# Filler matrix products on the tensor engine during the first pass of score maxima

A Trainium2 kernel in raw Bass, reviewed for correctness before it was run.

## The reference

~~~python
import numpy as np
import jax
import jax.numpy as jnp
def _softmax(x, axis=-1):
    return jax.nn.softmax(x, axis=axis)
def _gelu(x):
    return jax.nn.gelu(x, approximate=True)
def _silu(x):
    return jax.nn.silu(x)
def _sigmoid(x):
    return jax.nn.sigmoid(x)
def _layernorm(x, axis=-1, eps=1e-05):
    m = jnp.mean(x, axis=axis, keepdims=True)
    v = jnp.var(x, axis=axis, keepdims=True)
    return (x - m) / jnp.sqrt(v + eps)
def _scatter_add(tgt, idx, src, axis=0):
    return tgt.at[idx].add(src)
def _segment_sum(src, seg, n):
    return jax.ops.segment_sum(src, seg, n)
kernel_name = 'mk_prb_d1_jaxref_r8_b80a78'
def setup_inputs(seed: int=0):
    np.random.seed(seed)
    _w = jnp.asarray
    def _L0_attn_setup():
        import jax, jax.numpy as jnp
        import numpy as np
        B, N, D_IN, D_OUT = (4, 256, 128, 128)
        key = jax.random.key(seed)
        k = jax.random.split(key, 6)
        x = jax.random.normal(k[0], (B, N, D_IN), dtype=jnp.float32)
        sc_in = 1.0 / np.sqrt(D_IN)
        sc_out = 1.0 / np.sqrt(D_OUT)
        W_spin = jax.random.uniform(k[1], (D_OUT, D_IN), jnp.float32, -sc_in, sc_in)
        b_spin = jax.random.uniform(k[2], (D_OUT,), jnp.float32, -sc_in, sc_in)
        W_global = jax.random.uniform(k[3], (D_OUT, D_OUT), jnp.float32, -sc_out, sc_out)
        W_J = jax.random.uniform(k[4], (D_OUT, D_OUT), jnp.float32, -sc_out, sc_out)
        beta = jnp.ones((1,), dtype=jnp.float32)
        return {'x': x, 'W_spin': W_spin, 'b_spin': b_spin, 'W_global': W_global, 'W_J': W_J, 'beta': beta}
    _L0_attn_in = _L0_attn_setup()
    def _L0_ffn_setup():
        import jax, jax.numpy as jnp
        import numpy as np
        B, S, H = (1, 128, 128)
        E = 128
        NEXP = 16
        TOPK = 2
        ALPHA = 1.702
        LIMIT = 7.0
        def _moe_forward(x, Wg, bg, Wgu, bgu, Wd, bd):
            b, s, h = x.shape
            xt = x.reshape(-1, h)
            logits = xt @ Wg.T + bg
            top_vals, top_idx = jax.lax.top_k(logits, TOPK)
            rw = jax.nn.softmax(top_vals.astype(jnp.float32), axis=-1).astype(xt.dtype)
            onehot = jax.nn.one_hot(top_idx, NEXP, dtype=xt.dtype)
            cw = jnp.einsum('tk,tke->te', rw, onehot)
            gu = jnp.einsum('th,ehf->tef', xt, Wgu) + bgu[None]
            gate = gu[..., ::2]
            up = gu[..., 1::2]
            gate = jnp.minimum(gate, LIMIT)
            up = jnp.clip(up, -LIMIT, LIMIT)
            glu = gate * jax.nn.sigmoid(gate * ALPHA)
            gated = (up + 1.0) * glu
            out_e = jnp.einsum('tef,efh->teh', gated, Wd) + bd[None]
            out = jnp.einsum('teh,te->th', out_e, cw)
            return out.reshape(b, s, h)
        key = jax.random.key(seed)
        ks = jax.random.split(key, 8)
        hidden_states = jax.random.normal(ks[0], (B, S, H), dtype=jnp.float32)
        Wg = jax.random.normal(ks[1], (NEXP, H), dtype=jnp.float32) / np.sqrt(H)
        bg = jax.random.normal(ks[2], (NEXP,), dtype=jnp.float32) * 0.01
        Wgu = jax.random.normal(ks[3], (NEXP, H, 2 * E), dtype=jnp.float32) / np.sqrt(H)
        bgu = jax.random.normal(ks[4], (NEXP, 2 * E), dtype=jnp.float32) * 0.01
        Wd = jax.random.normal(ks[5], (NEXP, E, H), dtype=jnp.float32) / np.sqrt(E)
        bd = jax.random.normal(ks[6], (NEXP, H), dtype=jnp.float32) * 0.01
        return {'hidden_states': hidden_states, 'Wg': Wg, 'bg': bg, 'Wgu': Wgu, 'bgu': bgu, 'Wd': Wd, 'bd': bd}
    _L0_ffn_in = _L0_ffn_setup()
    _d = {'L0_attn_x': _L0_attn_in['x'], 'L0_attn_W_spin': _L0_attn_in['W_spin'], 'L0_attn_b_spin': _L0_attn_in['b_spin'], 'L0_attn_W_global': _L0_attn_in['W_global'], 'L0_attn_W_J': _L0_attn_in['W_J'], 'L0_attn_beta': _L0_attn_in['beta'], 'L0_ffn_Wg': _L0_ffn_in['Wg'], 'L0_ffn_bg': _L0_ffn_in['bg'], 'L0_ffn_Wgu': _L0_ffn_in['Wgu'], 'L0_ffn_bgu': _L0_ffn_in['bgu'], 'L0_ffn_Wd': _L0_ffn_in['Wd'], 'L0_ffn_bd': _L0_ffn_in['bd']}
    _x0 = _d['L0_attn_x']
    _d['L0_attn_x'] = jax.random.normal(jax.random.fold_in(jax.random.key(seed), 1), (2, 2048, 128), dtype=_x0.dtype)
    del _x0
    return _d
def reference(L0_attn_x, L0_attn_W_spin, L0_attn_b_spin, L0_attn_W_global, L0_attn_W_J, L0_attn_beta, L0_ffn_Wg, L0_ffn_bg, L0_ffn_Wgu, L0_ffn_bgu, L0_ffn_Wd, L0_ffn_bd):
    def _L0_attn_ref(x, W_spin, b_spin, W_global, W_J, beta):
        import jax, jax.numpy as jnp
        import numpy as np
        B, N, D_IN, D_OUT = (4, 256, 128, 128)
        s = jnp.einsum('bni,oi->bno', x, W_spin) + b_spin
        mean_field = jnp.mean(s, axis=1, keepdims=True)
        global_influence = jnp.einsum('bmd,od->bmo', mean_field, W_global)
        energy_fields = jnp.einsum('bnd,od->bno', s, W_J)
        scale = 1.0 / jnp.sqrt(jnp.float32(s.shape[2]))
        scores = jnp.einsum('bnd,bmd->bnm', energy_fields, s) * scale
        affinities = jax.nn.softmax(scores, axis=-1)
        local_field = jnp.einsum('bnm,bmd->bnd', affinities, s)
        return jnp.tanh(beta * (s + global_influence + local_field))
    def _L0_ffn_ref(hidden_states, Wg, bg, Wgu, bgu, Wd, bd):
        import jax, jax.numpy as jnp
        import numpy as np
        B, S, H = (1, 128, 128)
        E = 128
        NEXP = 16
        TOPK = 2
        ALPHA = 1.702
        LIMIT = 7.0
        def _moe_forward(x, Wg, bg, Wgu, bgu, Wd, bd):
            b, s, h = x.shape
            xt = x.reshape(-1, h)
            logits = xt @ Wg.T + bg
            top_vals, top_idx = jax.lax.top_k(logits, TOPK)
            rw = jax.nn.softmax(top_vals.astype(jnp.float32), axis=-1).astype(xt.dtype)
            onehot = jax.nn.one_hot(top_idx, NEXP, dtype=xt.dtype)
            cw = jnp.einsum('tk,tke->te', rw, onehot)
            gu = jnp.einsum('th,ehf->tef', xt, Wgu) + bgu[None]
            gate = gu[..., ::2]
            up = gu[..., 1::2]
            gate = jnp.minimum(gate, LIMIT)
            up = jnp.clip(up, -LIMIT, LIMIT)
            glu = gate * jax.nn.sigmoid(gate * ALPHA)
            gated = (up + 1.0) * glu
            out_e = jnp.einsum('tef,efh->teh', gated, Wd) + bd[None]
            out = jnp.einsum('teh,te->th', out_e, cw)
            return out.reshape(b, s, h)
        return _moe_forward(hidden_states, Wg, bg, Wgu, bgu, Wd, bd)
    x = L0_attn_x
    xn = _layernorm(x, axis=-1)
    x = x + _L0_attn_ref(xn, L0_attn_W_spin, L0_attn_b_spin, L0_attn_W_global, L0_attn_W_J, L0_attn_beta) + _L0_ffn_ref(xn, L0_ffn_Wg, L0_ffn_bg, L0_ffn_Wgu, L0_ffn_bgu, L0_ffn_Wd, L0_ffn_bd)
    return x
_drawn_inputs = setup_inputs
def setup_inputs(seed=0):
    import zlib
    import numpy as np
    out = dict(_drawn_inputs(seed))
    spreads = {}
    factors = {'L0_attn_W_global': 2.949, 'L0_attn_W_J': 5.979, 'L0_ffn_bgu': 8.0, 'L0_ffn_bd': 8.0}
    for name, (base, spread) in spreads.items():
        noise = np.random.default_rng([zlib.crc32(name.encode()), seed]).standard_normal(out[name].shape)
        drawn = base * np.exp(spread * noise) if base else spread * noise
        out[name] = jnp.asarray(drawn.astype(out[name].dtype))
    for name, factor in factors.items():
        out[name] = (out[name] * factor).astype(out[name].dtype)
    return out
~~~

## The kernel before

This version passed the check below.

Parts that the change does not touch are left out, as marked.

~~~python
from contextlib import ExitStack
import concourse.bass as bass
from concourse import mybir
F32 = mybir.dt.float32
F32R = mybir.dt.float32r
BF16 = mybir.dt.bfloat16
U32 = mybir.dt.uint32
I32 = mybir.dt.int32
ALU = mybir.AluOpType
ACT = mybir.ActivationFunctionType
AX = mybir.AxisListType
P = 128
EPS = 1e-5
LIMIT = 7.0
ALPHA = 1.702
def build(nc, x, W_spin, b_spin, W_global, W_J, beta, Wg, bg, Wgu, bgu, Wd, bd, out):
    NB, N, D = x.shape
    NE, _, F2 = Wgu.shape
    F = F2 // 2
    assert D == P and F == P and N == 2048 and NB == 2 and NE == 16
    TB = N // P
    NT = NB * TB
    CB = TB // 4
    NCH = NT // 4
    NSB = NCH
    STEPS = NSB * TB
    NSLOT_TILES = 2 * NT + NE
    NG = NSLOT_TILES // 4
    WC = F2 + D
    AC = D + NE
    SCALE = 1.0 / float(D) ** 0.5
    BIG = 3.0e38
    LAG = 2
    RING = 4
    MOE_AT = 5 * TB - 4
    x_v = x.rearrange("b (p t) d -> b p t d", p=P)
    out_v = out.rearrange("b (p t) d -> b p t d", p=P)
    slots_x = nc.dram_tensor("slots_x", [NSLOT_TILES * P, D], F32, kind="Internal").ap()
    slots_y = nc.dram_tensor("slots_y", [NSLOT_TILES * P, 2 * D], F32, kind="Internal").ap()
    b_d = nc.dram_tensor("b_d", [NE, 2 * D], F32, kind="Internal").ap()
    b_slots = nc.dram_tensor("b_slots", [2, NSLOT_TILES * D], F32, kind="Internal").ap()
    eid_d = nc.dram_tensor("eid_d", [NSLOT_TILES, 1], I32, kind="Internal").ap()
    slots_x_v = slots_x.rearrange("(s p) d -> p s d", p=P)
    slots_y_v = slots_y.rearrange("(s p) d -> p s d", p=P)
    with ExitStack() as ctx:
        def sb(name, shape, dt=F32):
            return ctx.enter_context(nc.sbuf_tensor(name, shape, dt))
        def over(*groups):
            for group in groups[:-1]:
                with ExitStack() as turn:
                    yield [turn.enter_context(nc.sbuf_tensor(*t)) for t in group]
            yield [sb(*t) for t in groups[-1]]
        def sem(name):
            return ctx.enter_context(nc.semaphore(name))
# ... lines 55 to 76 left out
        th = sb("th", [P, 512])
        ident = sb("ident", [P, P])
        onesr = sb("onesr", [P, P], F32R)
        tri = sb("tri", [P, P], BF16)
# ... lines 81 to 85 left out
        AE = sb("AE", [P, NB, D + 2])
# ... lines 87 to 116 left out
        MASK = bufs[6].rearrange("p (e t) -> p e t", e=NE)
# ... lines 118 to 124 left out
        PS = ctx.enter_context(nc.psum_tensor("PS", [P, 8, 512], F32))
        S = PS[:, 0:3]
        E = PS[:, 3]
        MX = PS[:, 4:6]
        O = PS[:, 6:8]
        T = MX
# ... lines 131 to 137 left out
        xn_ready = [sem(f"xn_ready{c}") for c in range(NCH)]
        folded, turned_w, w_out = sem("folded"), sem("turned_w"), sem("w_out")
        w_cut, bend_fill, bend_out = sem("w_cut"), sem("bend_fill"), sem("bend_out")
        h_fill, h_out, h_cut = sem("h_fill"), sem("h_out"), sem("h_cut")
# ... lines 142 to 168 left out
        TURN_AT = {1 + 2 * i: 4 + i for i in range(4)}
        SPIN_AT = {4 + h: [(1, h)] for h in range(8)}
        GLOBAL_AT = {12: 0, 14: 1}
        COUNT_AT = {16: 0, 17: 1}
        ROW_HI_AT = {32 + c: c for c in range(CB)}
        ROW_LO_AT = {44 + c: c for c in range(CB)}
        WEIGHT_HI_AT = {20 + 2 * n: n for n in range(NE)}
        WEIGHT_LO_AT = {**{28 + n: (n,) for n in range(4)}, **{40 + n: (n,) for n in range(4, 8)},
# ... lines 177 to 325 left out
        def _(pool):
            g = nc.gpsimd
            g.memset(ident[:], 0.0).then_inc(consts, 1)
            g.memset(epsc[:], EPS).then_inc(consts, 1)
            g.memset(bend[:, 0:1], 0.0).then_inc(consts, 1)
            pool.wait_ge(consts, 3)
            g.affine_select(out=ident[:], in_=ident[:], compare_op=ALU.not_equal, fill=1.0, base=0,
                            pattern=[[-1, P]], channel_multiplier=1).then_inc(consts, 1)
            g.memset(tri[:], 1.0).then_inc(consts, 1)
            pool.wait_ge(consts, 5)
            g.affine_select(out=tri[:], in_=tri[:], compare_op=ALU.is_gt, fill=0.0, base=0,
                            pattern=[[1, P]], channel_multiplier=-1).then_inc(consts, 1)
            g.memset(onesb[:], 1.0).then_inc(consts, 1)
            g.memset(onesr[:].bitcast(F32), 1.0).then_inc(consts, 1)
            g.iota(iot[:], [[1, NSLOT_TILES]], base=0, channel_multiplier=0).then_inc(consts, 1)
            g.memset(xs[:, 0], 0.0).then_inc(consts, 1)
            g.memset(nmz[:], 0.0).then_inc(consts, 1)
            g.memset(AE[:, :, D:D + 2], 0.0).then_inc(consts, 1)
            pool.wait_ge(consts, 12)
            g.memset(AE[0:1, :, D:D + 1], 1.0).then_inc(consts, 1)
            g.memset(nhalf[:], -0.5).then_inc(consts, 1)
            g.memset(wb[:].bitcast(F32), 0.0).then_inc(wb_clear, 1)
            g.iota(pidx[:], [[0, 1]], base=0, channel_multiplier=1).then_inc(route_consts, 1)
            def rows_hi(c):
                g.tensor_copy(rows[c // CB][:, 0, 4 * (c % CB):4 * (c % CB) + 4], xn[:, 4 * c:4 * c + 4]).then_inc(row_h[c // CB], 1)
            def rows_lo(c):
                b, t = c // CB, 4 * (c % CB)
                g.tensor_tensor(rows[b][:, 1, t:t + 4], xn[:, 4 * c:4 * c + 4], rows[b][:, 0, t:t + 4].bitcast(F32),
                                ALU.subtract).then_inc(row_l[b], 1)
            def rows_of(c):
                rows_hi(c)
                pool.wait_ge(row_h[0], c + 1)
                rows_lo(c)
            def scales(c):
                n, q = c - CB, slice(4 * c, 4 * c + 4)
                pool.wait_ge(dev_in, c + 1)
                g.tensor_scalar(mv[:, q, 1], mv[:, q, 1], EPS, None, ALU.add).then_inc(var_up, 1)
                g.tensor_scalar(mv[:, q, 0], mv[:, q, 0], -1.0, None, ALU.mult).then_inc(var_up, 1)
                pool.wait_ge(var_up, 2 * n + 2)
                g.tensor_tensor(rstd[:, q], mv[:, q, 1], nhalf[:], ALU.pow).then_inc(root, 1)
                pool.wait_ge(root, n + 1)
                g.tensor_tensor(shift[:, q], mv[:, q, 0], rstd[:, q], ALU.mult).then_inc(scale_ready, 1)
            for c in range(CB):
                pool.wait_ge(xn_ready[c], 1)
            pool.wait_ge(consts, 14)
            rows_of(0)
            rows_of(1)
            scales(4)
            rows_of(2)
            rows_of(3)
            def fold(k):
                q = slice(k * NE // 4, (k + 1) * NE // 4)
                g.tensor_tensor(w_f[:, q, 0:F2], w_f[:, q, 0:F2], wgu0[:, q], ALU.subtract).then_inc(wfold, 1)
            scales(5)
            pool.wait_ge(ld_e, 32)
            pool.wait_ge(ld_e0, 16)
            fold(0)
            fold(1)
            for c in range(6, NCH):
                scales(c)
                if c >= 6:
                    pool.wait_ge(scale_ready, c - CB + 1)
                    for t in range(4 * c, 4 * c + 4):
                        ins = g.tensor_scalar(xn[:, t, 1:D], xn[:, t, 1:D], rstd[:, t:t + 1], shift[:, t:t + 1], ALU.mult, ALU.add)
                    ins.then_inc(xn_ready[c], 1)
            pool.wait_ge(xn_ready[NCH - 1], 1)
            fold(2)
            fold(3)
            pool.wait_ge(wfold, 4)
            g.memset(MASK, 1.0).then_inc(route_consts, 1)
            g.tensor_scalar(rev, iot[:, 0:NE], -1.0, float(NE), ALU.mult, ALU.add).then_inc(route_consts, 1)
            g.tensor_scalar(j128, iot[:, 0:NT], float(P), None, ALU.mult).then_inc(route_consts, 1)
            pool.wait_ge(route_consts, 2)
            g.memset(MASK[:, :, 0:1], 0.0).then_inc(route_consts, 1)
            flat, half = [P, NE, NT], [P, TB, NE]
            oh3 = ohb.rearrange("p (t e) -> p t e", t=NT)
            for b in range(NB):
                tb = slice(b * TB, b * TB + TB)
                for c in range(2):
                    pool.wait_ge(route_dve, 3 * b + c + 1)
                    g.tensor_tensor(KEY[:, tb], KEY[:, tb], bc(rev, half, 1), ALU.mult).then_inc(route_pool, 1)
                if b:
                    pool.wait_ge(exp_dlt, 1)
                    g.tensor_scalar(mk[:, 7], mk[:, 5], 1.0, None, ALU.add).then_inc(share, 1)
                pool.wait_ge(route_dve, 3 * b + 3)
                g.tensor_tensor(oh3[:, tb], OH1[:, tb], OH2[:, tb], ALU.add).then_inc(oh_ready, 1)
            pool.wait_ge(share, 2)
            g.tensor_tensor(w12[:, 1], w12[:, 0], mk[:, 5], ALU.mult).then_inc(share, 1)
            INC_E, TOT_E = (w.rearrange("p (e t) -> p e t", e=NE) for w in (bufs[4], bufs[3]))
            pool.wait_ge(route_dve, 7)
            g.tensor_tensor(INC_E, INC_E, TOT_E, ALU.subtract).then_inc(route_pool, 1)
            pool.wait_ge(route_dve, 8)
            pool.wait_ge(route_pool, 5)
            g.tensor_tensor(INC_E, INC_E, bc(small[:, 4], flat, 2), ALU.add).then_inc(route_pool, 1)
            pool.wait_ge(route_dve, 9)
            g.tensor_tensor(KEY, OH1, RANK, ALU.mult).then_inc(route_pool, 1)
            g.tensor_tensor(TOT, OH2, RANK, ALU.mult).then_inc(route_pool, 1)
            pool.wait_ge(zeroed, 16)
            pool.wait_ge(s_hi, s_no["T", NCH - 1] + 1)
            for c in range(2):
                if c:
                    pool.wait_ge(eid_ready, 1)
                    pool.wait_ge(bd_kept, 16)
                    pool.indirect_dma_start(b_rows[:].rearrange("t s n -> t (s n)").bitcast(F32), None, b_d,
                                            bass.IndirectOffsetOnAxis(ap=eid_u[0:NSLOT_TILES], axis=0)).then_inc(b_found, 16)
                    pool.wait_ge(route_done, 1)
                    g.memset(rows[1][:, 0, :, 0:1].bitcast(F32), 1.0)
                    g.memset(rows[1][:, 1, :, 0:1].bitcast(F32), 0.0).then_inc(row_c, 1)
                pool.wait_ge(routed, c + 1)
                pool.wait_ge(share, 3)
                for q in range(4):
                    if c:
                        pool.wait_ge(scat[0][q], 16 * NT // 4)
                    part = slice(q * NT // 4, (q + 1) * NT // 4)
                    g.tensor_copy(xn[:, part, 0], w12[:, c, part]).then_inc(weights_in, 1)
                    pool.wait_ge(weights_in, 4 * c + q + 1)
                    for t in range(part.start, part.stop):
                        pool.indirect_dma_start(slots_x, bass.IndirectOffsetOnAxis(ap=posu[:, c, t:t + 1], axis=0),
                                                xn[:, t], None).then_inc(scat[c][0 if c else q], 16)
            def weights_out(n):
                u = n % 2
                pool.wait_ge(xg_in[u], 16 * (n // 2 + 1))
                g.tensor_copy(w_slot[:, n], xy[:, u, :, 0]).then_inc(w_kept, 1)
                pool.wait_ge(w_kept, n + 1)
                g.memset(xy[:, u, :, 0], 1.0).then_inc(ones_in, 1)
            weights_out(0)
            weights_out(1)
            for n in range(NG):
                u = n % 2
                if n + 2 < NG:
                    weights_out(n + 2)
                pool.wait_ge(up_ready, n + 1)
                pool.wait_ge(gate_ready, n + 1)
                g.tensor_tensor(gu_sb[:, u, 1], gu_sb[:, u, 1], gu_sb[:, u, 0], ALU.mult).then_inc(au_ready, 1)
            pool.wait_ge(y_out[0], 16 * (NG // 2))
            pool.wait_ge(y_out[1], 16 * (NG // 2))
            for k in range(NSB):
                for c in range(2):
                    if c and k >= 2:
                        pool.wait_ge(both_added, k - 1)
                    if c == 0 and k >= 4:
                        pool.wait_ge(stored[k - 4], 16)
                    for t in range(4):
                        pool.indirect_dma_start((made[:, k % 4], gy[:, k % 2])[c][:, t], None, slots_y,
                                                bass.IndirectOffsetOnAxis(ap=posu[:, c, 4 * k + t:4 * k + t + 1], axis=0)
                                                ).then_inc(gat[k] if k < 7 else (gat_last, gat_half[t // 2])[c], 16)
        @block.tensor
        def _(pe):
            mm, turn = nc.tensor.matmul, nc.tensor.transpose
            def three(o, ah, al, bh, bl, start=True, stop=True):
                mm(o, ah, bh, start=start, stop=False)
                mm(o, ah, bl, start=False, stop=False)
                return mm(o, al, bh, start=False, stop=stop)
            def s_bank(*use):
                n = s_no[use]
                if n >= 3:
                    pe.wait_ge(s_lo, n - 2)
                return S[:, n % 3]
            def e_bank(*use):
                if e_before(use):
                    pe.wait_ge(e_free, e_before(use))
                return e_at(use)
            def mx_bank(k, q):
                n = mx_no(k, q)
                if n >= 2:
                    before, use = divmod(n - 2, 17)
                    if use == 16:
                        pe.wait_ge(cr_done, before + 1)
                    else:
                        pe.wait_ge(mx_free, 16 * before + use + 1)
                return MX[:, n % 2]
            pe.wait_ge(consts, 4)
            pe.wait_ge(folded, 2)
            pe.wait_ge(ld_g, 48)
            pe.wait_ge(ld_w, 48)
            turn(O[:, 0, 0:P], spinT[:], ident[:])
            turn(O[:, 0, P:P + NE], wg_f[:], ident[0:NE, 0:NE])
            turn(O[:, 0, 2 * P:3 * P], w3_st[:, 2], ident[:]).then_inc(turned_w, 1)
            mm(O[:, 1, 0:P], w3_st[:, 1], spinT[:], start=True, stop=True).then_inc(bend_fill, 1)
            def turn_tokens(c):
                o = s_bank("T", c)
                pe.wait_ge(xn_ready[c], 1)
                for a in range(4):
                    m = turn(o[:, a * P:(a + 1) * P], xn[:, 4 * c + a], ident[:])
                m.then_inc(s_fill, 1)
            def queries(k):
                o = s_bank("G", k)
                b, c = k // CB, k % CB
                pe.wait_ge(s_lo, s_no["T", k] + 1)
                xh, xl = (xT[b][:, a, 512 * c:512 * c + 512] for a in range(2))
                three(o, Hh[:], Hl[:], xh, xl).then_inc(s_fill, 1)
            def maxima(k, q, a, c):
                o = mx_bank(k, q)
                if q == 0:
                    pe.wait_ge(s_hi, s_no["G", k] + 1)
                mm(o, gq[:, k % 3, 0, a * P:(a + 1) * P], xT[k // CB][:, 0, 512 * c:512 * c + 512],
                   start=True, stop=True).then_inc(mx_fill, 1)
            def shift_row(k):
                o = mx_bank(k, 16)
                pe.wait_ge(nmz_ready, k + 1)
                for a in range(4):
                    m = turn(o[:, a * P:(a + 1) * P], nmz[:, a], ident[:])
                m.then_inc(mx_fill, 1)
            def idle_products(n):
                for _ in range(n):
                    mm(O[:, 1, P:2 * P], ident[:], ident[:], start=True, stop=True)
            turn_tokens(0)
            pe.wait_ge(bend_out, 1)
            pe.wait_ge(w_out, 1)
            mm(O[:, 1, P:2 * P], spinT[:], bend[:], start=True, stop=True)
            mm(O[:, 1, 2 * P:3 * P], spinT[:], wglT[:], start=True, stop=True).then_inc(h_fill, 1)
            turn_tokens(1)
            pe.wait_ge(h_cut, 1)
            idle_products(3)
            turn_tokens(2)
            idle_products(3)
            queries(0)
            turn_tokens(3)
            def spins_and_logits(b, h):
                o = e_bank("S", b, h)
                pe.wait_ge(s_lo, s_no["T", CB * b + h // 2] + 1)
                for a in range(2):
                    t = 2 * h + a
                    tok = slice(t * P, (t + 1) * P)
                    m = three(o[:, a * AC:(a + 1) * AC], xT[b][:, 0, tok], xT[b][:, 1, tok], RGh[:], RGl[:])
                m.then_inc(e_fill, 1)
            pe.wait_ge(w_cut, 1)
            for c in range(CB):
                pe.wait_ge(s_hi, s_no["T", c] + 1)
                if c == 2:
                    queries(1)
                for a in range(4):
                    maxima(0, 4 * c + a, a, c)
                    if a % 2:
                        spins_and_logits(0, 2 * c + a // 2)
            pe.wait_ge(consts, 13)
            shift_row(0)
            def turn_slots(u, bank, count):
                pe.wait_ge(ones_in, count)
                for a in range(4):
                    m = turn(T[:, bank, a * P:(a + 1) * P], xy[:, u, a], ident[:])
                m.then_inc(t_fill, 1)
            def score(i):
                k, j = divmod(i, TB)
                b = k // CB
                o = s_bank("X", i)
                if MOE_AT <= i < MOE_AT + 3:
                    pe.wait_ge(up_ready, NG if s_no["X", i] % 3 == 2 else NG - 1)
                if j == 0:
                    pe.wait_ge(cr_done, k + 1)
                    if b and k == CB:
                        pe.wait_ge(s_lo, s_no["T", NCH - 1] + 1)
                three(o, xT[b][:, 0, j * P:(j + 1) * P], xT[b][:, 1, j * P:(j + 1) * P],
                      gq[:, k % 3, 0], gq[:, k % 3, 1]).then_inc(s_fill, 1)
            def values(i):
                k, j = divmod(i, TB)
                b = k // CB
                if j == 0 and k >= 2:
                    pe.wait_ge(o_kept, k - 1)
                if i == MOE_AT:
                    pe.wait_ge(y_last, 3)
                if i == 5 * TB:
                    pe.wait_ge(y_ready, 2 * NG - 3)
                if k == 0 and j % 4 == 0:
                    pe.wait_ge(row_l[0], j // 4 + 1)
                if k == CB and j == 0:
                    pe.wait_ge(row_l[1], CB)
                    pe.wait_ge(row_c, 1)
                pe.wait_ge(s_lo, s_no["X", i] + 1)
                m = three(O[:, k % 2], rows[b][:, 0, j], rows[b][:, 1, j], ph[:, i % RING], pl[:, i % RING],
                          start=j == 0 or i == MOE_AT, stop=j == TB - 1 or i == MOE_AT - 1)
                m.then_inc(pv_done, 1)
            def global_row(b):
                o = e_bank("M", b)
                pe.wait_ge(mean_ready, b + 1)
                mm(o[:, 0:P], mean_bc[:], Cg[:], start=True, stop=True).then_inc(e_fill, 1)
            def count_pairs(k):
                o = e_bank("R", k)
                pe.wait_ge(oh_ready, 2)
                mm(o, (onesb, tri)[k][:], ohb, start=True, stop=True).then_inc(e_fill, 1)
            def fields(k, h):
                if (k, h) == (7, 1):
                    pe.wait_ge(cr_done, NSB)
                o = MX[:, 0] if (k, h) == (7, 1) else e_bank("F", k, h)
                b = k // CB
                pe.wait_ge(o_kept, k + 1 + (k == 7 and h))
                pe.wait_ge(e_free, e_no["M", b] + 1)
                for a in range(2):
                    w, q = D + 2, slice((2 * h + a) * P, (2 * h + a + 1) * P)
                    if k == MOE_AT // TB:
                        mm(o[:, a * w:(a + 1) * w], oT_part[:, q], AE[:, b], start=True, stop=False)
                    m = mm(o[:, a * w:(a + 1) * w], oT[:, q], AE[:, b], start=k != MOE_AT // TB, stop=True)
                m.then_inc(e_fill, 1)
            def step(i):
                k, j = divmod(i, TB)
                if not MOE_AT <= i < MOE_AT + 4:
                    score(i)
                if i in TURN_AT:
                    turn_tokens(TURN_AT[i])
                if query_at(i):
                    queries(query_at(i))
                if k + 1 < NSB:
                    for q in maxima_at(j):
                        maxima(k + 1, q, q // 4, q % 4)
                    if j == 13:
                        shift_row(k + 1)
                if i >= LAG and not MOE_AT <= i < MOE_AT + LAG:
                    values(i - LAG)
                if i in (MOE_AT - 2, MOE_AT - 1):
                    pe.wait_ge(mx_free, 16 * (MOE_AT // TB + 1) + 15 + i % 2)
                    turn_slots(i % 2, 1 - i % 2, i % 2 + 1)
                for use in SPIN_AT.get(i, ()):
                    spins_and_logits(*use)
                if i in GLOBAL_AT:
                    global_row(GLOBAL_AT[i])
                if i in COUNT_AT:
                    count_pairs(COUNT_AT[i])
                if field_at(i):
                    fields(*field_at(i))
            for i in range(MOE_AT):
                step(i)
            w_all = w2[:].rearrange("p s e n -> p s (e n)")
            wh2, wl2 = w_all[:, 0], w_all[:, 1]
            def experts_of(g):
                _, columns = nc.values_load_multi_w_load_instructions(
                    cols_of[:, g], engines=(mybir.EngineType.PE,), min_val=0, max_val=(NE - 1) * WC,
                    skip_runtime_bounds_check_because="the chip's own list of experts")
                return columns
            def gate_up(u, columns):
                xh, xl = slotT[u]
                for a, e in enumerate(columns):
                    cols = bass.ds(e, F2)
                    m = three(PS[:, 2 * u + a // 2, (a % 2) * F2:(a % 2 + 1) * F2], xh[:, a], xl[:, a], wh2[:, cols], wl2[:, cols])
                m.then_inc(gu_done, 1)
            def turn_gated(g, u, bank):
                pe.wait_ge(ga_ready, g + 1)
                for a in range(4):
                    m = turn(T[:, bank, a * P:(a + 1) * P], gu_sb[:, u, 1, a * P:(a + 1) * P], ident[:])
                m.then_inc(t_fill, 1)
            def down(g, u, columns):
                gh, gl = gatedT[u]
                for h in range(2):
                    o = O[:, h].rearrange("p (a s n) -> p a s n", a=2, s=2)
                    if isinstance(g, int) and g == NG - 1:
                        pe.wait_ge(y_last, h + 1)
                    elif not (isinstance(g, int) and g == 0):
                        pe.wait_ge(y_ready, 2 * g + h - 1)
                    cols = [bass.ds(columns[2 * h + a] + F2, D) for a in range(2)]
                    for a in range(2):
                        mm(o[:, a], gh[:, 2 * h + a], w_all[:, :, cols[a]], start=a == 0, stop=False)
                    for a in range(2):
                        mm(o[:, a, 0], gl[:, 2 * h + a], wh2[:, cols[a]], start=False, stop=False)
                    if h == 0:
                        pe.wait_ge(b_in[u], b_uses(g, u))
                    m = mm(o[:, :, 0], onesr[:], wb[:, u, 2 * P * h:2 * P * h + 2 * P], start=False, stop=True)
                    m.then_inc(y_done, 1)
            def b_uses(g, u):
                return 8 * (g - u) + 16
            def expert_step(g, columns, rows=True, results=True):
                u = g % 2
                pe.wait_ge(t_lo, rows_fill(g) + 1)
                gate_up(u, columns[g])
                if rows:
                    pe.wait_ge(t_lo, rows_fill(g + 1) + 1)
                    turn_slots(u, 0, g + 3)
                if g + 1 < NG:
                    columns[g + 1] = experts_of(g + 1)
                if results:
                    pe.wait_ge(t_lo, gated_fill(g - 2) + 1)
                turn_gated(g - 1, 1 - u, 1)
                if results:
                    down(g - 2, u, columns.pop(g - 2))
            values(MOE_AT - 2)
            values(MOE_AT - 1)
            pe.wait_ge(cols_in, 16)
            columns = {0: experts_of(0)}
            pe.wait_ge(w_lo, NE)
            pe.wait_ge(t_lo, rows_fill(0) + 1)
            pe.wait_ge(s_lo, s_no["X", MOE_AT - 1] + 1)
            gate_up(0, columns[0])
            pe.wait_ge(t_lo, rows_fill(1) + 1)
            turn_slots(0, 0, 3)
            pe.wait_ge(e_free, e_no["F", 3, 1] + 1)
            columns[1] = experts_of(1)
            expert_step(1, columns, results=False)
            for g in range(2, NG):
                expert_step(g, columns, rows=g + 2 < NG)
            score(MOE_AT)
            pe.wait_ge(t_lo, gated_fill(NG - 2) + 1)
            down(NG - 2, 0, columns[NG - 2])
            turn_gated(NG - 1, 1, 0)
            score(MOE_AT + 1)
            score(MOE_AT + 2)
            pe.wait_ge(t_lo, gated_fill(NG - 1) + 1)
            down(NG - 1, 1, columns[NG - 1])
            score(MOE_AT + 3)
            for i in range(MOE_AT, STEPS):
                step(i)
            for i in range(STEPS - LAG, STEPS):
                values(i)
            fields(7, 0)
            fields(7, 1)
        @block.scalar
        def _(act):
            A = nc.scalar.activation
            def deviation(c):
                act.wait_ge(dev_in, c + 1)
                A(rstd[:, 4 * c:4 * c + 4], mv[:, 4 * c:4 * c + 4, 1], ACT.Sqrt, bias=epsc[:]).then_inc(dev_out, 1)
            def normalise(c, first=0, last=4):
                if c < CB:
                    act.wait_ge(rstd_ready, c + 1)
                else:
                    act.wait_ge(scale_ready, c - CB + 1)
                for t in range(4 * c + first, 4 * c + last):
                    ins = A(xn[:, t, 1:D], xn[:, t, 1:D], ACT.Identity, bias=shift[:, t:t + 1], scale=rstd[:, t:t + 1])
                if last == 4:
                    ins.then_inc(xn_ready[c], 1)
            def tokens_hi(c):
                n, b = s_no["T", c], c // CB
                act.wait_ge(s_fill, n + 1)
                A(xT[b][:, 0, 512 * (c % CB):512 * (c % CB) + 512], S[:, n % 3], ACT.Identity,
                  accum_out=xsum[:, b, c % CB:c % CB + 1]).then_inc(s_hi, 1)
            def queries_hi(k):
                n = s_no["G", k]
                act.wait_ge(s_fill, n + 1)
                A(gq[:, k % 3, 0], S[:, n % 3], ACT.Copy).then_inc(s_hi, 1)
            def spins_out(b, h):
                act.wait_ge(e_fill, e_no["S", b, h] + 1)
                t = b * TB + 2 * h
                A(sl[:, t:t + 2], e_at(("S", b, h))[:, 0:2 * AC].rearrange("p (a n) -> p a n", a=2), ACT.Copy).then_inc(e_free, 1)
            act.wait_ge(consts, 3)
            A(warm[:], epsc[:], ACT.Sqrt)
            deviation(0)
            act.wait_ge(turned_w, 1)
            A(wglT[:], O[:, 0, 2 * P:3 * P], ACT.Copy).then_inc(w_out, 1)
            act.wait_ge(bend_fill, 1)
            A(bend[:, 1:P], O[:, 1, 1:P], ACT.Copy, scale=SCALE).then_inc(bend_out, 1)
# ... lines 763 to 770 left out
            tokens_hi(1)
            A(RGh[:], O[:, 0, 0:AC], ACT.Copy).then_inc(w_out, 1)
            tokens_hi(2)
            queries_hi(0)
# ... lines 775 to 777 left out
            A(AE[:, 0, 0:D], O[:, 0, 0:D], ACT.Copy)
            A(AE[:, 1, 0:D], O[:, 0, 0:D], ACT.Copy).then_inc(w_out, 1)
            A(warm[:], epsc[:], ACT.Exp)
            spins_out(0, 0)
# ... lines 782 to 819 left out
            def mean_out(b):
                act.wait_ge(mean_in, b + 1)
                if b:
                    act.wait_ge(e_fill, e_no["M", b - 1] + 1)
                A(mean_bc[:], ident[:], ACT.Identity, bias=xsum[:, b, CB:CB + 1], scale=0.0).then_inc(mean_ready, 1)
            def squash(k):
                act.wait_ge(e_free, e_no["F", k, 1] + 1)
# ... lines 827 to 925 left out
        def _(dve):
# ... lines 927 to 973 left out
            def shifts(k):
                dve.wait_ge(mx_free, 16 * k + 16)
                v.tensor_reduce(nmz[:, :, 0], mx4[:], AX.X, ALU.max, negate=True).then_inc(nmz_ready, 1)
            def mean_step(b):
                dve.wait_ge(s_hi, s_no["T", CB * b + CB - 1] + 1)
# ... lines 979 to 1011 left out
            tokens_lo(1)
            dve.wait_ge(w_out, 2)
            v.tensor_tensor(RGl[:], O[:, 0, 0:AC], RGh[:].bitcast(F32), ALU.subtract).then_inc(w_cut, 1)
            tokens_lo(2)
# ... lines 1016 to 1035 left out
            TOT_F, INC_F = bufs[3], bufs[4]
            TOT_E, INC_E, KEY_E = (w.rearrange(by_expert, e=NE) for w in (bufs[3], bufs[4], bufs[0]))
# ... lines 1038 to 1101 left out
            CHOOSE_AT = {7: (0, 0), 9: (0, 1), 10: (0, 2), 11: (0, 3), 12: (1, 0), 13: (1, 1), 14: (1, 2), 15: (1, 3)}
            ROUTE_AT = {16: 4, 17: 5, 18: 6, 19: 7, 20: 8, 22: 9, 23: 10, 24: 11, 25: 12}
# ... lines 1104 to 1123 left out
            ADD_X_AT = {40: 0, 54: 1, 66: 2, 78: 3, 94: 4, 110: 5, 126: 6}
            BOTH_AT = {MOE_AT + 11 + 6 * k: k for k in range(7)}
            PARTS_AT = {MOE_AT + 12 + 6 * k: k for k in range(7)}
            FINISH_AT = {MOE_AT + 13 + 6 * k + 2 * (k == 6): k for k in range(7)}
# ... lines 1128 to 1182 left out
            def gated(g, u):
                dve.wait_ge(th_ready, g + 1)
                dve.wait_ge(au_ready, g + 1)
                v.scalar_tensor_tensor(out=gu_sb[:, u, 1], in0=th[:], scalar=1.0, in1=gu_sb[:, u, 1],
                                       op0=ALU.add, op1=ALU.mult).then_inc(ga_ready, 1)
            def expert_step(g, u, rows=True):
                gate_up(g, u)
                if rows:
# ... lines 1191 to 1232 left out
_INS = ["L0_attn_x", "L0_attn_W_spin", "L0_attn_b_spin", "L0_attn_W_global", "L0_attn_W_J", "L0_attn_beta",
        "L0_ffn_Wg", "L0_ffn_bg", "L0_ffn_Wgu", "L0_ffn_bgu", "L0_ffn_Wd", "L0_ffn_bd"]
def kernel(**inputs):
# ... lines 1236 to 1241 left out
    for name in _INS:
        a = _np.ascontiguousarray(inputs[name])
        arrays[f"in_{name}"] = a
        args.append(nc.dram_tensor(f"in_{name}", a.shape, _mybir.dt.from_np(a.dtype), kind="ExternalInput").ap())
    shape = inputs["L0_attn_x"].shape
    args.append(nc.dram_tensor("out_y", shape, _mybir.dt.float32, kind="ExternalOutput").ap())
# ... lines 1248 to 1251 left out
~~~

## The change

The change keeps the tensor engine busy during the opening maxima loop, where it would otherwise idle while other engines drain its results, so that its clock stays at the full rate. A helper `busy_products` multiplies the identity by itself into a spare quarter of the first `O` bank. It runs 18 times after the first token chunk and 8 times after the second. Each batch follows a wait that the last weight copy out of that bank has finished, and the first attention values later overwrite the whole bank.

~~~diff
--- before.py
+++ after.py
@@ -528,8 +528,11 @@
                 m.then_inc(mx_fill, 1)
             def idle_products(n):
                 for _ in range(n):
                     mm(O[:, 1, P:2 * P], ident[:], ident[:], start=True, stop=True)
+            def busy_products(n):
+                for _ in range(n):
+                    mm(O[:, 0, 3 * P:4 * P], ident[:], ident[:], start=True, stop=True)
             turn_tokens(0)
             pe.wait_ge(bend_out, 1)
             pe.wait_ge(w_out, 1)
             mm(O[:, 1, P:2 * P], spinT[:], bend[:], start=True, stop=True)
@@ -557,8 +560,11 @@
                 for a in range(4):
                     maxima(0, 4 * c + a, a, c)
                     if a % 2:
                         spins_and_logits(0, 2 * c + a // 2)
+                if c < 2:
+                    pe.wait_ge(w_out, 3)
+                    busy_products((18, 8)[c])
             pe.wait_ge(consts, 13)
             shift_row(0)
             def turn_slots(u, bank, count):
                 pe.wait_ge(ones_in, count)
~~~

## The check

The check is the build for the chip, then a run in the instruction-level simulator with its race detector on. The run must end, and the outputs must be finite and agree with the reference within bounds. The ways it can end:

A. it passes
B. a data race: two accesses to the same memory (SBUF, PSUM or DRAM) that nothing orders, a PSUM bank conflict among them
C. a semaphore race: a wait that different increments can meet, or an increment or clear that is not ordered with a wait and can change what the wait sees
D. deadlock or hang: instructions wait on each other for ever, whether the build finds the cycle, the simulator stops, or the run times out
E. NaN or inf turns up in an output or on the way
F. wrong values: finite, but they differ from the reference by more than the check allows
G. a read of memory that was never written or still holds another tile's data, or an access out of bounds
H. the build refuses the kernel: no space, an operand or instruction that the hardware rules do not allow, or a check of the builder such as low-precision accumulation
I. the chip stops the program with an error

## The review, before the run

The change adds one PE wait and 26 matmuls. They write `O[:, 0, 3 * P:4 * P]`, which is bank 6, columns 384 to 511. No data is read from those columns, but the columns alone do not make the write safe. The PSUM page of the Trainium skill says that two engines on one bank and quadrant collide even at disjoint columns. Every reader of bank 6 must therefore be finished.

**Readers of bank 6 before the filler.** The bank is filled by the three `turn(O[:, 0, ...])` calls.
- ACT copies `wglT` from columns 256 to 383 and raises `w_out` to 1.
- ACT copies `RGh` from `O[:, 0, 0:AC]` and raises it to 2.
- DVE computes `RGl` from the same columns and raises `w_cut`. PE passes `pe.wait_ge(w_cut, 1)` before the loop.
- ACT copies `AE[:, 0, 0:D]` and then `AE[:, 1, 0:D]`. Only the second increments, to 3. ACT runs in order, so 3 covers both copies.

The filler waits `pe.wait_ge(w_out, 3)`, which together with `w_cut` closes every reader shown. The `bend` copy and the `h_fill` products use `O[:, 1]`, which is bank 7.

**Semaphore count.** The visible increments of `w_out` are exactly three, all on ACT in program order. DVE's `dve.wait_ge(w_out, 2)` for `RGh` agrees with that count. The second wait, at c = 1, is already met. No clear of `w_out` is visible.

**Deadlock.** PE now needs ACT to reach the `AE` copies after chunk 0.
- ACT's nearest visible work before them is `tokens_hi(1)`, `RGh`, `tokens_hi(2)` and `queries_hi(0)`. It is fed by `turn_tokens`, the `turn(O[:, 0, ...])` calls and `queries(0)`, all issued before the loop.
- Three ACT lines between `queries_hi(0)` and the copies are hidden. A cycle needs one of them to depend on PE work after chunk 0, such as `queries_hi(1)`, whose product is issued at c = 2.
- The old order argues against that. `spins_out(0, 0)` follows the `AE` copies on ACT. The first four spin products precede `queries(1)`, and they cannot all have separate banks: S and MX are taken, leaving at most E and the two O banks. So the old PE already needed `e_free` from `spins_out(0, 0)` before `queries(1)`.
- If E is the only bank, `spins_and_logits(0, 1)` already implied `w_out` 3 inside chunk 0.
- `tokens_hi(3)` among the hidden lines would be safe, because `turn_tokens(3)` precedes the loop.

**Later users of bank 6.** `values(0)` writes `O[:, 0]` on PE in program order, with `start` true at j = 0 and all 512 columns. It overwrites the filler and resets the accumulation bits.

**Open groups.** A filler matmul with `start=True` clears the bits of all of bank 6. No group is open there, because the spin products finish their `three` chains before the filler and `values` starts later.

**Hidden bank choice.** `e_at` is not shown and could place some early spins in an O bank. The spins of chunk 0 could not use bank 6 without racing the `AE` reads, since the old PE had no `w_out` 3 wait there. Bank 7 would be harmless. A later spin in bank 6, still being read by ACT, would collide with the second batch. That is possible but unlikely.

**Operands.** `ident` is complete after `pe.wait_ge(consts, 4)`. The shapes, dtype and flags match `idle_products`, which already builds. The output is 128 fp32 columns within one bank.

**Numerics.** The values are zeros and ones, never read. No other result changes.

The least trusted place is the new `pe.wait_ge(w_out, 3)` against the three unseen ACT lines, followed by the unseen `e_at`.

Chances: A 88%, B 4%, C 1%, D 4%, E 0.5%, F 1%, G 0.5%, H 0.5%, I 0.5%.
Forecast: A

## The result

The version passed the check. It also gave the right result on a Trainium2 chip.

## An earlier try

An earlier version of this change failed with a data race:

~~~text
PsumBankConflict: PSUM bank conflict (core 0): PE WRITE(PS) and the earlier Activation READ(PS) both use PSUM bank 6, partitions 0-31, and nothing orders them: the earlier instruction is Activation instruction #22 and engine PE is only synchronized with Activation instructions through #18. Two engines may not access one 2048-byte PSUM bank within the same 32-partition quadrant at the same time, reads included and whether or not their bytes overlap (here partitions 0-127 on Activation and 0-127 on PE): the bank is one single-ported RAM per partition and the hardware does not arbitrate. On trn2 the NEFF runs to completion and NRT reports TRAINIUM_NC_ERROR_TYPE_PSUM_COLLISION (NRT_EXEC_COMPLETED_WITH_ERR, code 1004), a colliding read can return corrupted data and a colliding Activation or DVE write is mostly dropped; measured for every pairing of a PE write, an Activation read or write and a DVE read or write in one block, clean across quadrants and across banks. Order the two with a semaphore wait, or put them on different banks. (neuron-cc's scheduler fences such pairs, in a pass concourse does not run; Tile serializes the accesses to each PSUM bank.)
[cut]
~~~

From that version to this one:

~~~diff
--- before.py
+++ after.py
@@ -556,18 +556,19 @@
             for c in range(CB):
                 pe.wait_ge(s_hi, s_no["T", c] + 1)
                 if c == 2:
                     queries(1)
                 for a in range(4):
                     maxima(0, 4 * c + a, a, c)
                     if a % 2:
                         spins_and_logits(0, 2 * c + a // 2)
                 if c < 2:
+                    pe.wait_ge(w_out, 3)
                     busy_products((18, 8)[c])
             pe.wait_ge(consts, 13)
             shift_row(0)
             def turn_slots(u, bank, count):
                 pe.wait_ge(ones_in, count)
                 for a in range(4):
                     m = turn(T[:, bank, a * P:(a + 1) * P], xy[:, u, a], ident[:])
                 m.then_inc(t_fill, 1)
             def score(i):
~~~

## Which parts matter

Each of these was run through the same check:

- the change without its part at lines 561 to 561 (from `pe.wait_ge(consts, 13)`) of the kernel before: passed the check

## Why

The version holds because `pe.wait_ge(w_out, 3)` puts the filler products after the last early read of PSUM bank 6 that the printed ACT code shows. The earlier try decides this. It differs from the passing version by that line alone, and it failed with a bank conflict on bank 6.

**The copies out of bank 6.** In the printed code ACT reads bank 6 for `wglT`, for `RGh` and twice for `AE`. DVE reads it for `RGl`. PE already waits for `w_cut`, which DVE raises after its own wait for `w_out` at 2, so `wglT`, `RGh` and `RGl` were covered without the new line. The two `AE` copies come later on ACT, and only the second of them raises `w_out`, to 3. Nothing PE waited on before the filler reached that far.

The report says as much: PE was "only synchronized with Activation instructions through #18", and the conflicting read was "#22". Since the new wait alone removed the conflict, #22 must come no later than the second `AE` copy. Taken with the `w_cut` chain, it is one of the two `AE` copies. That last step is inference, because part of ACT's code is left out and the numbers cannot be counted.

**Columns do not help.** The `AE` copies read columns 0 to 127 and the filler writes 384 to 511. The report states that two engines conflict in a bank and quadrant whether or not their bytes overlap. A spare quarter of a bank is therefore not free while another engine still reads the rest.

**Small slips.** Without the wait, the race appears; that was run. A wait for 2 would add nothing beyond `w_cut`, and the `AE` copies would stay unordered (not run). Moving the third increment to the first `AE` copy would leave the second copy exposed (not run). The second trip's wait, at c = 1, is already met, since nothing shown clears `w_out`.

**Deadlock.** In code order PE issues `turn_tokens(0)` to `turn_tokens(3)` and `queries(0)` before the loop, and waits for `w_out` at 3 after chunk 0. On ACT the `AE` copies come after `queries_hi(0)` and three left-out lines. The run ended, so none of those lines needs PE work issued after the wait.

**Accumulation bits and later use.** Each filler product has `start=True`, which clears the written bits of all of bank 6. No group is open there: the spin products close their chains in `three`, and `values(0)` comes later on PE and opens with `start` true at j = 0. Nothing shown reads the filler, so no result should change. The pass agrees.

**The left-out part.** The run without the part at line 561 removes the wait and the products together and leaves only an unused helper. It is in effect the kernel before, and it separates nothing.

**Not settled.** Which `AE` copy was #22, which trip's product raised the report, and how `e_at` places the early spins are not shown. No run gives a time, so whether the filler speeds anything up is open.

## On a chip

Little is left open for correctness, because the result states that this version also gave the right answer on a Trainium2 chip. Whether the filler keeps the tensor clock up is not measured by any run shown; the Trainium skill's page on TensorE says that sustained activity releases the half-rate clock and that an idle window brings it back, which does not show what these 26 products do.

## The review in hindsight

The forecast was right. The step that decided it was listing every reader of bank 6 shown, disjoint columns included, and then matching the last one, the second `AE` copy, to the third increment of `w_out`. The earlier try shows that this was exactly the order needed.

One side argument does not hold up as support. For deadlock the review offered "If E is the only bank, `spins_and_logits(0, 1)` already implied `w_out` 3 inside chunk 0." Had that been the case, the earlier try's filler, which follows those spins on PE, would already have been ordered after the `AE` copies and would not have conflicted with one. So, on the reading that #22 is an `AE` copy, the premise is false. The placement sits in left-out code, and the sentence was conditional. The other argument, that four spins cannot all have their own banks, is not contradicted by the report.

The review left two places open, the hidden ACT lines and `e_at`. The passing run closes both for this kernel.

## What to carry to other kernels

When filler or warm-up matmuls go into spare columns of a PSUM bank, list every access to that bank by another engine and order the filler after each engine's last earlier one; the conflict is by bank and quadrant, not by column. Check that the waits cover each engine's final access and not merely the ones an older wait already covers. Here a chain through another engine covered three reads and missed the two later `AE` copies. Then check that no accumulation group is open in the bank, that the next matmul group there starts a fresh one, and that the next access by another engine is ordered after the filler.
